# Attention layer: four one-hot buffers instead of two, its group loop re-peeled, and the shared row constants split by lifetime to make room

A Trainium2 kernel in raw Bass, reviewed for correctness before it was run.

## The reference

~~~python
import numpy as np
import jax
import jax.numpy as jnp
def _softmax(x, axis=-1):
    return jax.nn.softmax(x, axis=axis)
def _gelu(x):
    return jax.nn.gelu(x, approximate=True)
def _silu(x):
    return jax.nn.silu(x)
def _sigmoid(x):
    return jax.nn.sigmoid(x)
def _layernorm(x, axis=-1, eps=1e-05):
    m = jnp.mean(x, axis=axis, keepdims=True)
    v = jnp.var(x, axis=axis, keepdims=True)
    return (x - m) / jnp.sqrt(v + eps)
def _scatter_add(tgt, idx, src, axis=0):
    return tgt.at[idx].add(src)
def _segment_sum(src, seg, n):
    return jax.ops.segment_sum(src, seg, n)
kernel_name = 'mk_gnn_preln_d2_gnn_r8_703ef8'
def setup_inputs(seed: int=0):
    np.random.seed(seed)
    _w = jnp.asarray
    def _rec_inputs():
        import jax
        import jax.numpy as jnp
        _gk = jax.random.key(seed)
        x = -0.000124 + 1 * jax.random.normal(jax.random.fold_in(_gk, 1), (6250, 256), jnp.float32)
        _s = jax.random.randint(jax.random.fold_in(_gk, 2), (50000,), 0, 6250, jnp.int32)
        _d = jax.random.randint(jax.random.fold_in(_gk, 3), (50000,), 0, 6250, jnp.int32)
        _loop = jnp.arange(6250, dtype=jnp.int32)
        src = jnp.concatenate([_s, _d, _loop])
        dst = jnp.concatenate([_d, _s, _loop])
        _o = jnp.argsort(dst, stable=True)
        src = src[_o]
        dst = dst[_o]
        edge_weight = jax.random.uniform(jax.random.fold_in(_gk, 12), (106250,), jnp.float32, 0.0, 0.999999)
        return (x, src, dst, edge_weight)
    x, src, dst, edge_weight = _rec_inputs()
    def _L0_gnn_setup():
        import jax, jax.numpy as jnp
        import numpy as np
        N_NODES = 18870
        N_EDGES = 150000
        DIM = 256
        EPS = 1e-05
        def _layer_norm(x, g, b):
            mu = jnp.mean(x, axis=-1, keepdims=True)
            var = jnp.mean(jnp.square(x - mu), axis=-1, keepdims=True)
            return (x - mu) * jax.lax.rsqrt(var + EPS) * g + b
        def _gcn_conv(x, edge_index, edge_weight, W, b):
            n = x.shape[0]
            row, col = (edge_index[0], edge_index[1])
            loop = jnp.arange(n, dtype=row.dtype)
            row = jnp.concatenate([row, loop])
            col = jnp.concatenate([col, loop])
            ew = jnp.concatenate([edge_weight, jnp.ones((n,), dtype=x.dtype)])
            deg = jax.ops.segment_sum(ew, col, num_segments=n)
            dis = jnp.where(deg > 0, jax.lax.rsqrt(jnp.where(deg > 0, deg, 1.0)), 0.0)
            norm = dis[row] * ew * dis[col]
            h = x @ W.T
            msg = h[row] * norm[:, None]
            out = jax.ops.segment_sum(msg, col, num_segments=n)
            return out + b
        def _block(x, edge_index, edge_weight, g, bln, W, b):
            h = _layer_norm(x, g, bln)
            h = _gcn_conv(h, edge_index, edge_weight, W, b)
            h = jax.nn.relu(h)
            return x + h
        key = jax.random.key(seed)
        ks = jax.random.split(key, 8)
        s = 0.05
        return {'x': jax.random.normal(ks[0], (N_NODES, DIM), dtype=jnp.float32), 'edge_index': jax.random.randint(ks[1], (2, N_EDGES), 0, N_NODES, dtype=jnp.int64) if jax.config.jax_enable_x64 else jax.random.randint(ks[1], (2, N_EDGES), 0, N_NODES).astype(jnp.int32), 'edge_weight': jax.random.uniform(ks[2], (N_EDGES,), dtype=jnp.float32), 'ln6_g': jnp.ones((DIM,), jnp.float32), 'ln6_b': jnp.zeros((DIM,), jnp.float32), 'W6': jax.random.normal(ks[3], (DIM, DIM), jnp.float32) * s, 'b6': jnp.zeros((DIM,), jnp.float32), 'ln7_g': jnp.ones((DIM,), jnp.float32), 'ln7_b': jnp.zeros((DIM,), jnp.float32), 'W7': jax.random.normal(ks[4], (DIM, DIM), jnp.float32) * s, 'b7': jnp.zeros((DIM,), jnp.float32), 'Wp': jax.random.normal(ks[5], (DIM, DIM), jnp.float32) * s, 'bp': jnp.zeros((DIM,), jnp.float32)}
    _L0_gnn_all = _L0_gnn_setup()
    _L0_gnn_in = {k: v for k, v in _L0_gnn_all.items() if k in ('ln6_g', 'ln6_b', 'W6', 'b6', 'ln7_g', 'ln7_b', 'W7', 'b7', 'Wp', 'bp')}
    del _L0_gnn_all
    def _L1_gnn_setup():
        import jax, jax.numpy as jnp
        import numpy as np
        N = 1250
        E = 40000
        IN = 256
        H = 4
        C1 = 64
        C2 = 256
        def _segment_softmax(logits, seg, n):
            m = jax.lax.stop_gradient(jax.ops.segment_max(logits, seg, num_segments=n))
            e = jnp.exp(logits - m[seg])
            s = jax.ops.segment_sum(e, seg, num_segments=n)
            return e / (s[seg] + 1e-16)
        def _prelu(x, a):
            return jnp.where(x > 0, x, a * x)
        key = jax.random.key(seed)
        ks = jax.random.split(key, 12)
        g = lambda k, shp: jax.random.normal(k, shp, jnp.float32) * 0.05
        return {'x': jax.random.normal(ks[0], (N, IN), jnp.float32), 'edge_index': jax.random.randint(ks[1], (2, E), 0, N), 'gat_W': g(ks[2], (IN, H * C1)), 'att_src': g(ks[3], (H, C1)), 'att_dst': g(ks[4], (H, C1)), 'gat_bias': jnp.zeros((H * C1,), jnp.float32), 'prelu1_a': jnp.full((H * C1,), 0.25, jnp.float32), 'Wq': g(ks[5], (H * C1, C2)), 'bq': jnp.zeros((C2,), jnp.float32), 'Wk': g(ks[6], (H * C1, C2)), 'bk': jnp.zeros((C2,), jnp.float32), 'Wv': g(ks[7], (H * C1, C2)), 'bv': jnp.zeros((C2,), jnp.float32), 'Wskip': g(ks[8], (H * C1, C2)), 'bskip': jnp.zeros((C2,), jnp.float32), 'prelu2_a': jnp.full((C2,), 0.25, jnp.float32)}
    _L1_gnn_all = _L1_gnn_setup()
    _L1_gnn_in = {k: v for k, v in _L1_gnn_all.items() if k in ('gat_W', 'att_src', 'att_dst', 'gat_bias', 'prelu1_a', 'Wq', 'bq', 'Wk', 'bk', 'Wv', 'bv', 'Wskip', 'bskip', 'prelu2_a')}
    del _L1_gnn_all
    return {'x': x, 'src': src, 'dst': dst, 'edge_weight': edge_weight, 'L0_gnn_ln6_g': _L0_gnn_in['ln6_g'], 'L0_gnn_ln6_b': _L0_gnn_in['ln6_b'], 'L0_gnn_W6': _L0_gnn_in['W6'], 'L0_gnn_b6': _L0_gnn_in['b6'], 'L0_gnn_ln7_g': _L0_gnn_in['ln7_g'], 'L0_gnn_ln7_b': _L0_gnn_in['ln7_b'], 'L0_gnn_W7': _L0_gnn_in['W7'], 'L0_gnn_b7': _L0_gnn_in['b7'], 'L0_gnn_Wp': _L0_gnn_in['Wp'], 'L0_gnn_bp': _L0_gnn_in['bp'], 'L1_gnn_gat_W': _L1_gnn_in['gat_W'], 'L1_gnn_att_src': _L1_gnn_in['att_src'], 'L1_gnn_att_dst': _L1_gnn_in['att_dst'], 'L1_gnn_gat_bias': _L1_gnn_in['gat_bias'], 'L1_gnn_prelu1_a': _L1_gnn_in['prelu1_a'], 'L1_gnn_Wq': _L1_gnn_in['Wq'], 'L1_gnn_bq': _L1_gnn_in['bq'], 'L1_gnn_Wk': _L1_gnn_in['Wk'], 'L1_gnn_bk': _L1_gnn_in['bk'], 'L1_gnn_Wv': _L1_gnn_in['Wv'], 'L1_gnn_bv': _L1_gnn_in['bv'], 'L1_gnn_Wskip': _L1_gnn_in['Wskip'], 'L1_gnn_bskip': _L1_gnn_in['bskip'], 'L1_gnn_prelu2_a': _L1_gnn_in['prelu2_a']}
def reference(x, src, dst, edge_weight, L0_gnn_ln6_g, L0_gnn_ln6_b, L0_gnn_W6, L0_gnn_b6, L0_gnn_ln7_g, L0_gnn_ln7_b, L0_gnn_W7, L0_gnn_b7, L0_gnn_Wp, L0_gnn_bp, L1_gnn_gat_W, L1_gnn_att_src, L1_gnn_att_dst, L1_gnn_gat_bias, L1_gnn_prelu1_a, L1_gnn_Wq, L1_gnn_bq, L1_gnn_Wk, L1_gnn_bk, L1_gnn_Wv, L1_gnn_bv, L1_gnn_Wskip, L1_gnn_bskip, L1_gnn_prelu2_a):
    import jax
    import jax.numpy as jnp
    def _L0_gnn_ref(x, edge_index, edge_weight, ln6_g, ln6_b, W6, b6, ln7_g, ln7_b, W7, b7, Wp, bp):
        import jax, jax.numpy as jnp
        import numpy as np
        N_NODES = 18870
        N_EDGES = 150000
        DIM = 256
        EPS = 1e-05
        def _layer_norm(x, g, b):
            mu = jnp.mean(x, axis=-1, keepdims=True)
            var = jnp.mean(jnp.square(x - mu), axis=-1, keepdims=True)
            return (x - mu) * jax.lax.rsqrt(var + EPS) * g + b
        def _gcn_conv(x, edge_index, edge_weight, W, b):
            n = x.shape[0]
            row, col = (edge_index[0], edge_index[1])
            loop = jnp.arange(n, dtype=row.dtype)
            row = jnp.concatenate([row, loop])
            col = jnp.concatenate([col, loop])
            ew = jnp.concatenate([edge_weight, jnp.ones((n,), dtype=x.dtype)])
            deg = jax.ops.segment_sum(ew, col, num_segments=n)
            dis = jnp.where(deg > 0, jax.lax.rsqrt(jnp.where(deg > 0, deg, 1.0)), 0.0)
            norm = dis[row] * ew * dis[col]
            h = x @ W.T
            msg = h[row] * norm[:, None]
            out = jax.ops.segment_sum(msg, col, num_segments=n)
            return out + b
        def _block(x, edge_index, edge_weight, g, bln, W, b):
            h = _layer_norm(x, g, bln)
            h = _gcn_conv(h, edge_index, edge_weight, W, b)
            h = jax.nn.relu(h)
            return x + h
        x = _block(x, edge_index, edge_weight, ln6_g, ln6_b, W6, b6)
        x = _block(x, edge_index, edge_weight, ln7_g, ln7_b, W7, b7)
        return x @ Wp.T + bp
    def _L1_gnn_ref(x, edge_index, gat_W, att_src, att_dst, gat_bias, prelu1_a, Wq, bq, Wk, bk, Wv, bv, Wskip, bskip, prelu2_a):
        import jax, jax.numpy as jnp
        import numpy as np
        N = 1250
        E = 40000
        IN = 256
        H = 4
        C1 = 64
        C2 = 256
        def _segment_softmax(logits, seg, n):
            m = jax.lax.stop_gradient(jax.ops.segment_max(logits, seg, num_segments=n))
            e = jnp.exp(logits - m[seg])
            s = jax.ops.segment_sum(e, seg, num_segments=n)
            return e / (s[seg] + 1e-16)
        def _prelu(x, a):
            return jnp.where(x > 0, x, a * x)
        n = x.shape[0]
        loops = jnp.arange(n)
        src = jnp.concatenate([edge_index[0], loops])
        dst = jnp.concatenate([edge_index[1], loops])
        h = (x @ gat_W).reshape(n, H, C1)
        a_src = jnp.einsum('nhc,hc->nh', h, att_src)
        a_dst = jnp.einsum('nhc,hc->nh', h, att_dst)
        logits = jax.nn.leaky_relu(a_src[src] + a_dst[dst], negative_slope=0.2)
        alpha = _segment_softmax(logits, dst, n)
        msg = h[src] * alpha[:, :, None]
        x1 = jax.ops.segment_sum(msg, dst, num_segments=n).reshape(n, H * C1) + gat_bias
        x1 = _prelu(x1, prelu1_a)
        q = x1 @ Wq + bq
        k = x1 @ Wk + bk
        v = x1 @ Wv + bv
        s2, d2 = (edge_index[0], edge_index[1])
        scale = 1.0 / jnp.sqrt(jnp.float32(C2))
        logits2 = jnp.einsum('ec,ec->e', q[d2], k[s2]) * scale
        alpha2 = _segment_softmax(logits2, d2, n)
        out = jax.ops.segment_sum(v[s2] * alpha2[:, None], d2, num_segments=n)
        out = out + x1 @ Wskip + bskip
        return _prelu(out, prelu2_a)
    edge_index = jnp.stack([src, dst])
    h = jnp.maximum(_layernorm(x, axis=-1), 0.0)
    x = x + _L0_gnn_ref(h, edge_index, edge_weight, L0_gnn_ln6_g, L0_gnn_ln6_b, L0_gnn_W6, L0_gnn_b6, L0_gnn_ln7_g, L0_gnn_ln7_b, L0_gnn_W7, L0_gnn_b7, L0_gnn_Wp, L0_gnn_bp)
    h = jnp.maximum(_layernorm(x, axis=-1), 0.0)
    x = x + _L1_gnn_ref(h, edge_index, L1_gnn_gat_W, L1_gnn_att_src, L1_gnn_att_dst, L1_gnn_gat_bias, L1_gnn_prelu1_a, L1_gnn_Wq, L1_gnn_bq, L1_gnn_Wk, L1_gnn_bk, L1_gnn_Wv, L1_gnn_bv, L1_gnn_Wskip, L1_gnn_bskip, L1_gnn_prelu2_a)
    return x
_drawn_inputs = setup_inputs
def setup_inputs(seed=0):
    import zlib
    import numpy as np
    out = dict(_drawn_inputs(seed))
    spreads = {'L0_gnn_ln6_g': (1.0, 0.6),
     'L0_gnn_ln6_b': (0.0, 0.1),
     'L0_gnn_b6': (0.0, 0.1),
     'L0_gnn_ln7_g': (1.0, 0.6),
     'L0_gnn_ln7_b': (0.0, 0.1),
     'L0_gnn_b7': (0.0, 0.1),
     'L0_gnn_bp': (0.0, 0.1),
     'L1_gnn_gat_bias': (0.0, 0.1),
     'L1_gnn_prelu1_a': (0.25, 0.6),
     'L1_gnn_bq': (0.0, 2.0),
     'L1_gnn_bk': (0.0, 2.0),
     'L1_gnn_bv': (0.0, 0.1),
     'L1_gnn_bskip': (0.0, 0.1),
     'L1_gnn_prelu2_a': (0.25, 0.6)}
    factors = {'L1_gnn_att_src': 8.0, 'L1_gnn_att_dst': 29.269, 'L1_gnn_Wq': 21.854, 'L1_gnn_Wk': 8.0}
    for name, (base, spread) in spreads.items():
        noise = np.random.default_rng([zlib.crc32(name.encode()), seed]).standard_normal(out[name].shape)
        drawn = base * np.exp(spread * noise) if base else spread * noise
        out[name] = jnp.asarray(drawn.astype(out[name].dtype))
    for name, factor in factors.items():
        out[name] = (out[name] * factor).astype(out[name].dtype)
    return out
~~~

## The kernel before

This version passed the check below.

Parts that the change does not touch are left out, as marked.

~~~python
from contextlib import ExitStack
import concourse.bass as bass
from concourse import mybir
F32 = mybir.dt.float32
I32 = mybir.dt.int32
I16 = mybir.dt.int16
ALU = mybir.AluOpType
ACT = mybir.ActivationFunctionType
P = 128
N = 6250
E = 106250
D = 256
H = 4
HC = D // H
U = 8
GE = U * P
NG = -(-E // GE)
NC = NG * U
NT = -(-N // P)
NP = NT * P
NW = NP + P
ROW = 260
RW = D + 1
AGW = 264
UW = 16
GW = UW * P
NGW = NC // UW
NBW = 4
QW = 4
NLOOP = 8
LN_EPS = 1e-5
BIG = 1.0e30
IOA = bass.IndirectOffsetOnAxis
TW = 6
NCH = -(-NC // P)
TABLE_BITS = (1 << 14) - 1
TABLE_FITS = "the table is worked out from the group's own destinations"
WINDOW_FITS = "a group's windows end less than P nodes after the next group's first node"
class Shared:
    pass
class Tally:
    def __init__(self, eng, sem):
        self.eng, self.sem, self.base, self.k = eng, sem, 0, 0
    def at(self, base):
        self.base, self.k = base, 0
    def chain(self, ins):
        self.k += 1
        ins.then_inc(self.sem, 1)
        self.eng.wait_ge(self.sem, self.base + self.k)
        return ins
def load_pack(nc, m, eng, g):
    both = eng.value_load(m.ctw[0:1, bass.ds(g * TW + TW - 1, 1)]) & TABLE_BITS
    bounded = lambda v, lo, hi: nc.s_assert_within(v, lo, hi, skip_runtime_bounds_check_because=TABLE_FITS)
    return bounded(both & 63, 1, NT), bounded(both >> 6, 0, NT)
def semaphores(nc, c, tag):
# ... lines 56 to 59 left out
    def sem(name):
        sems.append(nc.alloc_semaphore(tag + name))
        return sems[-1]
    c.callback(release)
    return sem
def hold(m, eng):
    eng.sem_inc(m.held[str(eng.engine)], 1)
def window_start(nc, d0, i):
    return nc.s_assert_within(d0 + i * P, 0, NP - 1, skip_runtime_bounds_check_because=WINDOW_FITS)
def load_wide(nc, m, eng, g, keys):
    lim = {"d0": (0, 0, N - 1), "nwin": (1, 1, NT), "base": (2, 0, NGW + NT), "last": (3, 0, N - 1), "xb": (4, 0, NT)}
    return [nc.s_assert_within(eng.value_load(m.ctw[0:1, bass.ds(g * TW + k, 1)]) & TABLE_BITS, lo, hi,
                               skip_runtime_bounds_check_because=TABLE_FITS)
            for k, lo, hi in (lim[n] for n in keys)]
def prepare(nc, m, a):
    TB = 4
    NTB = NGW // TB
    A = 8
    B = P // A
    LB = 7
    NLB = NT // LB
    HG = NGW // 2
    assert NTB * TB == NGW and NLB * LB == NT and HG * 2 == NGW
    with ExitStack() as c:
        sb = lambda n, s, d=F32: c.enter_context(nc.sbuf_tensor("in_" + n, s, d))
        sem = semaphores(nc, c, "in_")
        pt = c.enter_context(nc.psum_tensor("in_ps", [P, 4, 512], F32))
        psW = c.enter_context(nc.psum_tensor("in_psW", [TB * A, 2, 512], F32))
        psX, psD = (c.enter_context(nc.psum_tensor("in_" + n, [P, 512], F32)) for n in ("psX", "psD"))
# ... lines 89 to 124 left out
        WLOADS = ((m.w6, "W6T"), (m.w7, "W7T"), (m.wp, "WpT"), (gw, "gat_W"), (gwT, "gat_WT"), (att, "att"),
                  (wqT, "WqT"), (wkb, "WkTb"), (m.wv, "Wv"), (m.wsk, "Wskip"))
        NWL = len(WLOADS) + 2 + len(m.ROWS) + 1
        ON_ACT = (0, 2, 4, 6)
# ... lines 129 to 139 left out
            nc.gpsimd.memset(zrow[:], 0.0).then_inc(s_set, 1)
            nc.gpsimd.memset(acc[:], 0.0).then_inc(s_set, 1)
            pool.wait_ge(s_acc, 1)
            hold(m, pool)
            for k in range(2):
                pool.wait_ge(s_half[k], 16)
                for g in range(k * HG, k * HG + HG):
                    d0, = load_wide(nc, m, pool, g, ("d0",))
                    to = acc[0:1, bass.ds(d0, P)]
                    y.chain(nc.gpsimd.tensor_tensor(to, to, part[0:1, (g % HG) * P:(g % HG) * P + P], ALU.add))
        @block.sync
        def _(sp):
            sp.dma_start(dstR[:], a["dst_cols"]).then_inc(s_ld, 16)
            with nc.allow_non_contiguous_dma(reason="first destination of each group"):
                sp.dma_start(d0w[0:1, 0:NGW], a["ends"][0:1, :, 0]).then_inc(s_ld, 16)
            sp.dma_start(m.wF[:, 0:NC], a["w_cols"]).then_inc(s_ld, 16)
            sp.dma_start(nxtI[:], a["next_cols"]).then_inc(s_ew, 16)
            sp.dma_start(endI[:], a["ends"].rearrange("k g p -> g k p")).then_inc(s_ew, 16)
            for k, n in enumerate(m.ROWS):
                sp.dma_start(m.rows[:, k, :], a[n].partition_broadcast(P)).then_inc(s_w, 16)
            sp.dma_start(m.srcI[:], a["src_cols"]).then_inc(s_w, 16)
            for t_, n in WLOADS:
                sp.dma_start(t_[:], a[n].rearrange("(k p) n -> p k n", p=P)).then_inc(s_w, 16)
            with nc.allow_non_contiguous_dma(reason="a column of biases"):
                sp.dma_start(bqc[:], a["bq"].rearrange("(k p) -> p k", p=P)).then_inc(s_w, 16)
            sp.dma_start(m.bsk[:], a["bskip"].rearrange("(a n) -> a n", a=1)).then_inc(s_w, 16)
            sp.wait_ge(s_sums, 2)
            with nc.allow_non_contiguous_dma(reason="the blocks of a group's own rows and columns"):
                for gi in range(TB):
                    sp.dma_start(m.wsum.rearrange("(t g a b) -> g a t b", g=TB, a=A, b=B)[gi],
                                 sums[gi * A:gi * A + A, :, gi, :]).then_inc(s_wst, 16)
            sp.wait_ge(s_wst, 16 * TB)
            sp.dma_start(part[:], m.wsum[0:HG * P].rearrange("(a n) -> a n", a=1)).then_inc(s_half[0], 16)
            sp.wait_ge(s_set, 2)
            for t_, n in ((m.t3, AGW), (m.xa, D), (m.sk, D), (m.t2, D), (m.x1, RW), (m.t4, RW), (m.qk, RW)):
                sp.dma_start(t_[NP - P:NW, :].rearrange("(k p) n -> p k n", p=P), zrow[:, :, 0:n]).then_inc(s_st, 16)
            for t_, n in ((m.t1, D), (m.h0, RW)):
                sp.dma_start(t_[NP:NW, :], zrow[:, 0, 0:n]).then_inc(s_st, 16)
# ... lines 178 to 184 left out
            places = m.relrow.rearrange("(c w e) -> w c e", w=P, e=P)
            sp.dma_start(places[:, 0:NC // P, :], rr[:, 0:NC // P, :]).then_inc(s_st, 16)
            sp.dma_start(places[0:NC % P, NC // P, :], rr[0:NC % P, NC // P, :]).then_inc(s_st, 16)
            for j in range(NLB):
                if j in ON_ACT:
                    sp.wait_ge(s_sca, ON_ACT.index(j) + 1)
                else:
                    sp.wait_ge(s_scd, j - (j + 1) // 2 + 1)
                sp.dma_start(rows(m.t1)[:, batch(j), :], h[:, batch(j), :]).then_inc(s_st, 16)
            sp.wait_ge(s_seg, 1)
            sp.dma_start(m.rmask.rearrange("(g e) -> g e", e=3 * (P + 1)), mks[:].rearrange("g k e -> g (k e)")).then_inc(s_st, 16)
            sp.wait_ge(s_st, 16 * (9 + 2 + NLB + 1))
        @block.vector
        def _(dve):
# ... lines 199 to 215 left out
            for t in range(NTB):
# ... lines 217 to 223 left out
                dve.wait_ge(s_v, y.base + y.k)
                nc.vector.tensor_tensor(hi[:, t % 2], hi[:, t % 2], each(m.wF[:, 0:NC], A), ALU.mult).then_inc(s_hi, 1)
            y.chain(nc.vector.memset(zero[:], 0.0))
            y.chain(nc.vector.tensor_tensor(spw[0:1, 0:NGW], d0w[0:1, 1:NGW + 1], d0w[0:1, 0:NGW], ALU.subtract))
# ... lines 228 to 295 left out
            def affine(j):
# ... lines 297 to 299 left out
                nc.vector.tensor_tensor(h[:, batch(j), :], h[:, batch(j), :],
                                        m.row("c6").unsqueeze(1).broadcast_to([P, LB, D]), ALU.add).then_inc(s_gc, 1)
            dve.wait_ge(s_w, 16 * NWL)
            first_stats(0)
            factors(0, 0, s_sd1, s_nm1)
# ... lines 305 to 323 left out
            dve.wait_ge(s_dT, 1)
            nc.vector.tensor_copy(dis[:], psD[:, 0:NT]).then_inc(s_dd, 1)
            dve.wait_ge(s_dd, 1)
            dve.wait_ge(s_gc, NLB)
            for j in range(NLB):
                if j not in ON_ACT:
                    nc.vector.tensor_tensor(h[:, batch(j), :], h[:, batch(j), :],
                                            dis[:, batch(j)].unsqueeze(2).broadcast_to([P, LB, D]), ALU.mult).then_inc(s_scd, 1)
            dve.wait_ge(s_ew, 32)
            rel, lastE = grp(m.relW[:, 0:NC]), grp(m.lastE[:])
# ... lines 334 to 471 left out
def gcn_layer(nc, m, tag, layer):
# ... lines 473 to 475 left out
    LD = 32 if layer == 1 else 48
    ST = 32
    KN = 9 if layer == 1 else 5
    with ExitStack() as c:
        sb = lambda n, s, d=F32: c.enter_context(nc.sbuf_tensor(tag + n, s, d))
        sem = semaphores(nc, c, tag)
        psb = lambda n: c.enter_context(nc.psum_tensor(tag + n, [P, 512], F32))
        G = sb("G", [P, NBW, UW, D])
# ... lines 484 to 548 left out
        def _(dve):
# ... lines 550 to 556 left out
            def node(n, between):
# ... lines 558 to 581 left out
                if layer == 1:
# ... lines 583 to 587 left out
                    y.chain(nc.vector.tensor_tensor(nb[:], nb[:], m.row("g7"), ALU.mult))
                    nc.vector.scalar_tensor_tensor(o2[:], m.row("c7"), dis, nb[:], ALU.mult, ALU.add).then_inc(s_res, 1)
                else:
                    dve.wait_ge(s_var, n + 1)
# ... lines 592 to 617 left out
        def _(pe):
# ... lines 619 to 623 left out
            def multiply(n, r, out, rhs, width, ready, done):
                pe.wait_ge(ready, n + 1)
                hold(m, pe)
                nc.tensor.matmul(out[:, 0:width], lt[:, r, 0:P], rhs[:, 0, 0:width], start=True, stop=False)
                nc.tensor.matmul(out[:, 0:width], lt[:, r, P:2 * P], rhs[:, 1, 0:width], start=False, stop=True).then_inc(done, 1)
            def step(n, j):
                if j == 0:
# ... lines 631 to 673 left out
        def _(act):
# ... lines 675 to 687 left out
            def result(n):
# ... lines 689 to 691 left out
                hold(m, act)
                nc.scalar.activation(t3[:], psG[:, 0:AGW], ACT.Copy, scale=rd[:, 0:1]).then_inc(s_res, 1)
            act.wait_ge(s_zero, 1)
            act.sem_inc(s_ev, 1)
            with act.Fori(0, NGW) as k:
                nwin, past = load_pack(nc, m, act, k)
                base = past + k
                with act.Fori(0, nwin) as i:
# ... lines 700 to 702 left out
                    hold(m, act)
                    nc.scalar.activation(stage[:], ps[:, 0:D], ACT.Copy).then_inc(s_ev, 1)
                    if layer == 2:
                        result(w)
                act.sem_inc(s_done, 1)
            base, = load_wide(nc, m, act, NGW, ("base",))
            node(base)
            if layer == 2:
                result(base)
def gat_layer(nc, m):
    tag = "g3_"
    LD, ST, NQ = 16, 48, UW // QW
    GL = UW * 16
    SW = HC + 1
    with ExitStack() as c:
        sb = lambda n, s, d=F32: c.enter_context(nc.sbuf_tensor(tag + n, s, d))
        sem = semaphores(nc, c, tag)
        psb = lambda n, s: c.enter_context(nc.psum_tensor(tag + n, s, F32))
        G, Gp = sb("G", [P, NBW, UW, AGW]), sb("Gp", [P, 2, UW, AGW])
        oh, ohT = sb("oh", [P, 2, UW, P]), sb("ohT", [P, UW, P])
        relx, relz, scol, stage = sb("relx", [P, UW]), sb("relz", [P, UW]), sb("scol", [P, H]), sb("stage", [P, AGW])
        win, winx, mkr = sb("win", [P, 2, H]), sb("winx", [P, H]), sb("mkr", [H, 2, 3 * (P + 1)])
        relb = sb("relb", [P, 2, UW * P], I16)
        L, F, W, M, W2 = (sb(n, [P, H, UW]) for n in ("L", "F", "W", "M", "W2"))
        T, z, mkx = sb("T", [P, 2, H, UW]), sb("z", [P, H, UW + 1]), sb("mkx", [P, 2, H, UW])
        run, In, Lb, Out = sb("run", [H, P + 1]), sb("In", [H, P]), sb("Lb", [H, P + 1]), sb("Out", [H, P])
        pf, rec, e = sb("pf", [1, H]), sb("rec", [P, AGW]), sb("e", [P, 2, H])
        v, v2, t4, lt, q_ = sb("v", [P, D]), sb("v2", [P, D]), sb("t4r", [P, RW]), sb("lt", [P, 2, P]), sb("q", [P, RW])
        skip = sb("skip", [P, D])
        mx, ls, m2, ab, sm, rs = (sb(n, [P, H]) for n in ("mx", "ls", "m2", "ab", "sm", "rs"))
        psA, psP, ps, psN, psO, psR = (psb("psA", [P, 512]), psb("psP", [P, 512]), psb("ps", [P, 512]), psb("psN", [P, 512]),
                                       psb("psO", [P, 512]), psb("psR", [P, 512]))
        psW, psK = psb("psW", [P, 512]), psb("psK", [P, 512])
        psB = psR[:, 256:256 + 2 * H].rearrange("p (j h) -> p j h", j=2)
        psF = psN[:, 272:272 + H]
        p = psP[:, 0:H * UW].rearrange("p (h u) -> p h u", h=H)
        s_g = [sem(f"gath{b}") for b in range(NBW)]
        s_mk = [sem(f"mk{b}") for b in range(2)]
        s_win = [sem(f"win{b}") for b in range(2)]
        s_rb = [sem(f"rb{b}") for b in range(2)]
        (s_zero, s_relx, s_oh, s_hT, s_pa, s_aq, s_pw, s_agx, s_ev, s_scol, s_pf, s_mkx, s_L, s_F, s_s1, s_rt, s_run, s_Lb, s_In,
         s_s2, s_cpy, s_bt, s_edge, s_W2, s_M, s_z, s_exp, s_lastM, s_gp, s_xch, s_xoh, s_xpa, s_xpu, s_xwin, s_own,
         s_node, s_ex, s_exn, s_e, s_used, s_red, s_x1, s_turn, s_lt, s_prod, s_res, s_st) = (sem(n) for n in (
             "zero", "relx", "oh", "hT", "pa", "aq", "pw", "agx", "ev", "scol", "pf", "mkx", "L", "F", "s1", "rt", "run", "Lb", "In",
             "s2", "cpy", "bt", "edge", "W2", "M", "z", "exp", "lastM", "gp", "xch", "xoh", "xpa", "xpu", "xwin", "own",
             "node", "ex", "exn", "e", "used", "red", "x1", "turn", "lt", "prod", "res", "st"))
        block = c.enter_context(nc.Block())
        heads = lambda t_: t_.rearrange("p u (h c) -> p u h c", h=H)
        uh = lambda t_: t_.rearrange("p h u -> p u h")
        flat = lambda t_: t_.rearrange("p h u -> p (h u)")
        cols = lambda t_, k: t_[:, bass.ds(k * UW, UW)]
        KN = 9
        def passes(eng, body):
            body(0, 0, 0, 0, None)
            with nc.Fori(0, (NGW - 1) // NLOOP, engines=bass.OrderedEngineSet([eng.engine]), hint_back_edge=True) as t:
                past = None
                for j in range(1, NLOOP + 1):
                    past = body(t * NLOOP + j, t * (NLOOP // NBW) + j // NBW, t * (NLOOP // 2) + j // 2, j % NBW, past)
            past = None
            for k in range((NGW - 1) // NLOOP * NLOOP + 1, NGW + 1):
                past = body(k, k // NBW, k // 2, k % NBW, past)
        def parts(k):
            if not isinstance(k, int):
                return True, True, True
            return k < NGW, k >= 1, k + 1 < NGW
        @block.gpsimd
        def _(pool):
            nc.gpsimd.memset(run[:], -BIG)
            nc.gpsimd.memset(Lb[:], -BIG)
            nc.gpsimd.memset(t4[:], 1.0)
            nc.gpsimd.memset(stage[:], 0.0).then_inc(s_zero, 1)
            for g in range(NGW):
                b = g % NBW
                if g >= NBW:
                    pool.wait_ge(s_gp, (g - NBW + 1) * NQ)
                for u in range(UW):
                    pool.indirect_dma_start(G[:, b, u, :], None, m.t3, IOA(ap=m.srcI[:, g * UW + u:g * UW + u + 1],
                                                                           axis=0)).then_inc(s_g[b], 16)
        @block.sync
        def _(sp):
# ... lines 783 to 796 left out
            def places(k, b):
                sp.dma_start(relb[:, b % 2, :], m.relrow[bass.ds(k * (UW * P), UW * P)].partition_broadcast(P)).then_inc(s_rb[b % 2], 16)
            def window(k, r):
                d0, = load_wide(nc, m, sp, k, ("d0",))
                sp.dma_start(win[:, r, :], m.t3[bass.ds(d0, P), ROW:AGW]).then_inc(s_win[r], 16)
            def row_masks(k, r):
                sp.dma_start(mkr[:, r, :], m.rmask[bass.ds(k * (3 * (P + 1)), 3 * (P + 1))].partition_broadcast(H)).then_inc(s_mk[r], 16)
            def body(k, kq, kh, b, past):
                logits, agg, lead = parts(k)
                if lead:
# ... lines 807 to 814 left out
                if logits:
                    d0, = load_wide(nc, m, sp, k, ("d0",))
                    nwin, xb = load_pack(nc, m, sp, k)
                    with sp.If(nwin > 1):
                        with sp.Fori(1, nwin) as i:
                            sp.wait_ge(s_xpa, xb + i)
                            hold(m, sp)
                            sp.dma_start(winx[:], m.t3[bass.ds(window_start(nc, d0, i), P), ROW:AGW]).then_inc(s_xwin, 16)
                if not isinstance(k, int) or k + 2 < NGW:
                    sp.wait_ge(s_s1, k + 1)
# ... lines 825 to 832 left out
                        with sp.Fori(1, nwin) as i:
                            turn(base + i, window_start(nc, d0, i), window_start(nc, d0, i - 1))
            sp.sem_inc(s_xpa, 1)
            sp.sem_inc(s_st, ST)
            for k in range(2):
                places(k, k)
                window(k, k)
            row_masks(0, 0)
            load(0)
            passes(sp, body)
            base, last = load_wide(nc, m, sp, NGW, ("base", "last"))
            store(base, last)
            sp.wait_ge(s_st, (base + 2) * ST)
            hold(m, sp)
        @block.vector
        def _(dve):
            y = Tally(dve, s_node)
            def one_hot(k, b, q):
                if not (isinstance(k, int) and k < 2):
                    dve.wait_ge(s_aq, (k - 2) * NQ + q + 1)
                    hold(m, dve)
                us = slice(q * QW, q * QW + QW)
                nc.vector.tensor_tensor(oh[:, b % 2, us, :], m.iota[:].unsqueeze(1).broadcast_to([P, QW, P]),
                                        relx[:, us].unsqueeze(2).broadcast_to([P, QW, P]), ALU.is_equal).then_inc(s_oh, 1)
            def turned_hot(b, value, q):
                dve.wait_ge(s_rb[b % 2], value)
                hold(m, dve)
                nc.vector.tensor_scalar(ohT[:, q * QW:q * QW + QW, :].rearrange("p u e -> p (u e)"),
                                        relb[:, b % 2, q * QW * P:(q + 1) * QW * P], m.iotap[:, 0:1], None,
                                        ALU.is_equal).then_inc(s_hT, 1)
            def extra_turned(b, i, fill):
                nc.vector.tensor_scalar(ohT[:].rearrange("p u e -> p (u e)"), relb[:, b % 2, :], m.steps[:, bass.ds(i, 1)],
                                        m.iotap[:, 0:1], ALU.subtract, ALU.is_equal).then_inc(s_xoh, 1)
                dve.wait_ge(s_xoh, fill + 1)
                hold(m, dve)
            def extra_hot(k, i, fill, ch):
                nc.vector.tensor_scalar(relz[:], cols(m.relW, k), m.steps[:, bass.ds(i, 1)], None, ALU.subtract).then_inc(s_xch, 1)
                dve.wait_ge(s_xch, ch + 1)
                for u in range(UW):
                    last = nc.vector.tensor_scalar(ohT[:, u, :], m.iota[:], relz[:, u:u + 1], None, ALU.is_equal)
                last.then_inc(s_xoh, 1)
# ... lines 874 to 876 left out
            def node_maxima(n):
# ... lines 878 to 882 left out
                y.k += 1
                nc.vector.tensor_tensor(ls[:], mine[:, :, HC], rec[:, ROW:AGW], ALU.add).then_inc(s_node, 1)
                y.chain(nc.vector.tensor_scalar(mx[:], sums[:, :, HC], 0.0, -BIG, ALU.is_equal, ALU.mult))
                y.k += 1
# ... lines 887 to 891 left out
            def node_factors(n):
# ... lines 893 to 898 left out
                y.chain(nc.vector.reciprocal(rs[:], sm[:]))
                nc.vector.tensor_tensor(e[:], e[:], rs[:].unsqueeze(1).broadcast_to([P, 2, H]), ALU.mult).then_inc(s_e, 1)
            def node_rows(n):
                y.at(n * KN + 8)
# ... lines 903 to 913 left out
            def node_prelu(n):
                dve.wait_ge(s_st, n * ST + ST)
                hold(m, dve)
                nc.vector.scalar_tensor_tensor(t4[:, 0:D], v[:], 0.0, m.row("prelu1"), ALU.min, ALU.mult).then_inc(s_x1, 1)
                dve.wait_ge(s_x1, n * 2 + 1)
                hold(m, dve)
# ... lines 920 to 948 left out
            def weigh(b, q):
                us = slice(q * QW, q * QW + QW)
                part = lambda t_: heads(t_[:, :, 0:ROW])[:, us, :, 0:HC]
                nc.vector.tensor_tensor(part(Gp[:, b % 2]), part(G[:, b]), uh(p)[:, us].unsqueeze(3).broadcast_to([P, QW, H, HC]),
                                        ALU.mult).then_inc(s_gp, 1)
            def body(k, kq, kh, b, past):
                logits, agg, lead = parts(k)
                r = b % 2
# ... lines 957 to 971 left out
                if lead:
                    dve.wait_ge(s_oh, k * NQ + NQ)
                    hold(m, dve)
                    nc.vector.tensor_copy(relx[:], cols(m.relW, k + 1)).then_inc(s_relx, 1)
# ... lines 976 to 1020 left out
                if logits:
# ... lines 1022 to 1024 left out
                    nc.vector.tensor_tensor(T[:], edge.unsqueeze(2).broadcast_to([P, 2, H, UW]),
                                            psB.unsqueeze(3).broadcast_to([P, 2, H, UW]), ALU.add).then_inc(s_edge, 1)
                    dve.wait_ge(s_edge, k + 1)
                    if agg:
# ... lines 1029 to 1043 left out
                if logits:
                    if not (isinstance(k, int) and k < 2):
                        dve.wait_ge(s_aq, (k - 1) * NQ)
                    if agg:
                        dve.wait_ge(s_agx, xb1 + 1)
                    hold(m, dve)
                    nc.vector.tensor_tensor(Gp[:, r, :, ROW:AGW], uh(M[:]),
                                            cols(m.lastE, k).unsqueeze(2).broadcast_to([P, UW, H]), ALU.mult).then_inc(s_lastM, 1)
                    dve.wait_ge(s_exp, k + 1)
                    hold(m, dve)
# ... lines 1054 to 1068 left out
        def _(pe):
            def score(k, kh, b, q):
                if q == 0:
                    pe.wait_ge(s_win[b % 2], kh * 16 + 16)
                pe.wait_ge(s_hT, k * NQ + q + 1)
                hold(m, pe)
                for u in range(q * QW, q * QW + QW):
# ... lines 1076 to 1085 left out
            def node_multiply(n):
# ... lines 1087 to 1091 left out
                for j in range(2):
                    nc.tensor.matmul(psK[:, 0:D], lt[:, j, :], m.wsk[:, j, :], start=(j == 0), stop=False)
                nc.tensor.matmul(psK[:, 0:D], m.ones[0:1, :], m.bsk[:], start=False, stop=True).then_inc(s_prod, 1)
            def body(k, kq, kh, b, past):
                logits, agg, lead = parts(k)
                b1 = (b - 1) % 2
                nwin1, xb1, n1 = 1, 0, 0
                if agg:
                    nwin1, xb1 = past or load_pack(nc, m, pe, k - 1)
                    n1 = xb1 + (k - 1)
                def add(q):
                    if q == 0:
                        pe.wait_ge(s_ev, n1 + 1)
                        pe.wait_ge(s_pw, k)
                    pe.wait_ge(s_gp, (k - 1) * NQ + q + 1)
                    hold(m, pe)
                    for u in range(q * QW, q * QW + QW):
                        if u == UW - 1:
                            pe.wait_ge(s_scol, k)
                            for h in range(H):
                                nc.tensor.matmul(ps[0:1, h * SW:h * SW + SW], scol[:, h:h + 1], stage[:, h * SW:h * SW + SW],
                                                 start=False, stop=False)
                        last = nc.tensor.matmul(ps[:, 0:AGW], oh[:, b1, u, :], Gp[:, b1, u, :], start=(u == 0), stop=(u == UW - 1))
                    last.then_inc(s_aq, 1)
                if agg:
                    pe.wait_ge(s_exp, k)
                    hold(m, pe)
                    nc.tensor.matmul(psF, m.ones[0:1, :], pf[:], start=True, stop=True).then_inc(s_pf, 1)
                    nc.tensor.matmul(psW[:], m.ident[:], m.rows[:, 0:2, :], start=True, stop=True)
                nwin, xb = load_pack(nc, m, pe, k)
                if logits:
                    with pe.If(nwin > 1):
                        with pe.Fori(1, nwin) as i:
                            e0 = xb + i - 1
                            pe.wait_ge(s_xoh, xb + xb1 + i)
                            hold(m, pe)
                            pe.wait_ge(s_xwin, e0 * 16 + 16)
                            hold(m, pe)
                            for u in range(UW):
                                last = nc.tensor.matmul(psA[:, u * H:u * H + H], ohT[:, u, :], winx[:], start=True, stop=True)
                            last.then_inc(s_xpa, 1)
# ... lines 1133 to 1174 left out
        def _(act):
# ... lines 1176 to 1195 left out
            def finish(n):
                act.wait_ge(s_red, n + 1)
                hold(m, act)
                nc.scalar.activation(stage[:], ps[:, 0:AGW], ACT.Copy).then_inc(s_ev, 1)
            def masks(k):
                nc.scalar.activation(mkx[:], m.mk01[:, bass.ds(k, 1)].rearrange("p a j u -> p (a j) u")
                                     .unsqueeze(2).broadcast_to([P, 2, H, UW]), ACT.Copy).then_inc(s_mkx, 1)
            def body(k, kq, kh, b, past):
                logits, agg, lead = parts(k)
                nwin1, xb1, n1 = 1, 0, 0
# ... lines 1206 to 1217 left out
                if logits:
# ... lines 1219 to 1224 left out
                    if not (isinstance(k, int) and k < 2):
                        act.wait_ge(s_aq, (k - 1) * NQ)
                    if agg:
                        act.wait_ge(s_agx, xb1 + 1)
                    hold(m, act)
                    nc.scalar.activation(heads(Gp[:, b % 2, :, 0:ROW])[:, :, :, HC], uh(z[:, :, 0:UW]), ACT.Exp).then_inc(s_pw, 1)
                if agg:
                    act.wait_ge(s_aq, k * NQ)
                    finish(n1)
                if agg:
# ... lines 1235 to 1255 left out
def transformer_layer(nc, m):
    tag = "g4_"
    LD, ST, NQ = 32, 16, UW // QW
    GL = QW * 16
    with ExitStack() as c:
        sb = lambda n, s, d=F32: c.enter_context(nc.sbuf_tensor(tag + n, s, d))
        sem = semaphores(nc, c, tag)
        psb = lambda n, s: c.enter_context(nc.psum_tensor(tag + n, s, F32))
        G = sb("G", [P, NBW, UW, RW])
# ... lines 1265 to 1289 left out
        cols = lambda t_, k: t_[:, bass.ds(k * UW, UW)]
        def passes(eng, body):
            past = None, None
            for k in range(3):
# ... lines 1294 to 1609 left out
        def _(pe):
# ... lines 1611 to 1616 left out
            def node_multiply(n):
# ... lines 1618 to 1621 left out
                last.then_inc(s_prod, 1)
            def body(k, kq, kh, b, past):
                logits, chain, agg, lead = parts(k)
                b2, r, r1 = (b - 2) % NBW, b % 2, (b - 1) % 2
# ... lines 1626 to 1630 left out
                def score(u):
                    if u % QW == 0:
                        pe.wait_ge(s_hT, k * NQ + u // QW + 1)
                    if u >= 2 or not (isinstance(k, int) and k == 0):
                        pe.wait_ge(s_pu, k * UW + u - 1)
                    nc.tensor.matmul(psA[:, u % 2, 0:RW], ohT[:, u, :], win[:, r, :], start=True, stop=True).then_inc(s_pa, 1)
                def add(u):
                    if u % QW == 0:
                        pe.wait_ge(s_gp, (k - 2) * NQ + u // QW + 1)
                    if u == UW - 1:
                        pe.wait_ge(s_ev, n2 + 1)
# ... lines 1642 to 1645 left out
                    if u % QW == QW - 1:
                        last.then_inc(s_aq, 1)
                def row_turn():
                    pe.wait_ge(s_s1, k)
# ... lines 1650 to 1657 left out
                def carry_factor():
                    pe.wait_ge(s_exp, k)
                    hold(m, pe)
                    nc.tensor.matmul(psF, m.ones[0:1, :], p[0:1, r1, UW:UW + 1], start=True, stop=True).then_inc(s_pf, 1)
                if agg:
                    with pe.If(nwin2 < 2):
# ... lines 1664 to 1682 left out
                if logits:
                    with pe.If(nwin > 1):
                        with pe.Fori(1, nwin) as i:
# ... lines 1686 to 1689 left out
                            for u in range(UW):
                                if u >= 2:
                                    pe.wait_ge(s_xpu, e0 * (UW + 1) + u - 1)
                                    hold(m, pe)
                                nc.tensor.matmul(psA[:, u % 2, 0:RW], ohx[:, u, :], winx[:], start=True, stop=True).then_inc(s_xpa, 1)
                            pe.wait_ge(s_xpu, e0 * (UW + 1) + UW)
                            hold(m, pe)
# ... lines 1697 to 1716 left out
        def _(act):
# ... lines 1718 to 1721 left out
            def finish(n, r):
                act.wait_ge(s_x1, n + 1)
                hold(m, act)
                nc.scalar.activation(stage[:], ps[:, r, 0:RW], ACT.Copy).then_inc(s_ev, 1)
            def weigh(us, src, r, s_to):
                for u in us:
                    last = nc.scalar.activation(src[:, u, :], src[:, u, :], ACT.Copy, scale=p[:, r, u:u + 1])
                last.then_inc(s_to, 1)
            def weigh_quad(q, b, r):
                weigh(range(q * QW, q * QW + QW), oh[:, b], r, s_gp)
            def body(k, kq, kh, b, past):
                logits, chain, agg, lead = parts(k)
                b1, r1, r = (b - 1) % 4, (b - 1) % 2, b % 2
# ... lines 1735 to 1754 left out
                if agg:
                    act.wait_ge(s_aq, (k - 1) * NQ)
                    finish(n2, r)
                if agg:
                    with act.If(nwin2 > 1):
                        with act.Fori(1, nwin2) as i:
                            act.wait_ge(s_xoh, xb + nwin - 1 + xb2 + i)
                            hold(m, act)
                            weigh(range(UW), ohx, r, s_xop)
                            node(n2 + i)
                            act.wait_ge(s_agx, xb2 + i + 1)
                            hold(m, act)
                            finish(n2 + i, r)
                return nwin, xb
            act.wait_ge(s_zero, 1)
            act.sem_inc(s_ev, 1)
            passes(act, body)
            base, = load_wide(nc, m, act, NGW, ("base",))
            node(base)
def build(nc, a, out):
    with ExitStack() as c:
        sb = lambda n, s, d=F32: c.enter_context(nc.sbuf_tensor(n, s, d))
        m = Shared()
        m.ROWS = ("g6", "c6", "b6", "g7", "c7", "b7", "bp", "gat_bias", "prelu1", "prelu2", "bv")
        m.ident, m.ones, m.iota = sb("ident", [P, P]), sb("ones", [P, P]), sb("iota", [P, P])
        m.iotap, m.eps = sb("iotap", [P, 1]), sb("eps", [P, 1])
        m.srcI, m.relW = sb("srcI", [P, NC], I32), sb("relW", [P, NC + UW])
        m.mk01, m.mkFL = sb("mk01", [P, NGW, 2, UW]), sb("mkFL", [P, NGW, 2, UW])
        m.steps, m.rcolW = sb("steps", [P, NT]), sb("rcolW", [P, NGW + 1])
        m.ctw = sb("ctw", [1, NGW * TW + TW], I32)
        m.wv, m.wsk = (sb(n, [P, 2, D]) for n in ("wv", "wsk"))
        m.bsk = sb("bsk", [1, D])
        m.rows = sb("rows", [P, len(m.ROWS), D])
        m.row = lambda n: m.rows[:, m.ROWS.index(n), :]
        dram = lambda n, s: nc.dram_tensor(n, s, F32, kind="Internal").ap()
        m.x, m.out = a["x"], out
        m.xa, m.t1, m.t2, m.sk = (dram(n, (NW, D)) for n in ("xa", "t1", "t2", "sk"))
        m.h0, m.x1 = dram("h0", (NW, RW)), dram("x1", (NW, RW))
        m.wsum, m.degd = dram("wsum", (NGW * P,)), dram("degd", (NP,))
        m.t3, m.t4, m.qk = dram("t3", (NW, AGW)), dram("t4", (NW, RW)), dram("qk", (NW, RW))
        m.rmask = dram("rmask", (NGW * 3 * (P + 1),))
        m.relrow = nc.dram_tensor("relrow", (NCH * P * P,), I16, kind="Internal").ap()
        m.held = {str(e.engine): c.enter_context(nc.semaphore(f"held{k}"))
                  for k, e in enumerate((nc.sync, nc.scalar, nc.vector, nc.tensor, nc.gpsimd))}
        with ExitStack() as first:
            sb = lambda n, s, d=F32: first.enter_context(nc.sbuf_tensor(n, s, d))
            m.lastE, m.wF, m.first = sb("lastE", [P, NC]), sb("wF", [P, NC + UW]), sb("first", [P, NT])
            m.w6, m.w7, m.wp = (sb(n, [P, 2, D]) for n in ("w6", "w7", "wp"))
            m.gw, m.wqk, m.bqk = sb("gw", [P, 2, AGW]), sb("wqk", [P, 2, D + 1]), sb("bqk", [1, D + 1])
            prepare(nc, m, a)
            gcn_layer(nc, m, "g1_", 1)
            gcn_layer(nc, m, "g2_", 2)
            gat_layer(nc, m)
        transformer_layer(nc, m)
def kernel(**inputs):
    import numpy as np
    import concourse.bacc as bacc
    from concourse.bass_utils import run_bass_kernel_spmd as run
    i = {k: np.asarray(v) for k, v in inputs.items()}
    L0 = lambda n: i["L0_gnn_" + n]
    L1 = lambda n: i["L1_gnn_" + n]
    pad = NC * P - E
    dst = np.concatenate([np.full(1, -2, np.int32), i["dst"], np.full(pad, -1, np.int32), np.full(1, -3, np.int32)])
    src = np.concatenate([i["src"], np.zeros(pad, np.int32)])
    w = np.concatenate([i["edge_weight"], np.zeros(pad, np.float32)])
    cols = lambda v: np.ascontiguousarray(v.reshape(NGW, P, UW).transpose(1, 0, 2).reshape(P, NC))
    per = lambda v, e: v.reshape(NGW, P, UW)[:, :, e]
    after = per(dst[2:], UW - 1).copy()
    after[:, -1] = -3
    ends = np.stack([per(dst[1:-1], 0), per(dst[1:-1], UW - 1), per(dst[:-2], 0), after])
# ... lines 1825 to 1840 left out
    aps = {k[:-3]: nc.dram_tensor(k, v.shape, mybir.dt.from_np(v.dtype), kind="ExternalInput").ap() for k, v in ins.items()}
    out = nc.dram_tensor("out", (NW, D), F32, kind="ExternalOutput").ap()
# ... lines 1843 to 1845 left out
~~~

## The change

The attention layer's one-hot matrices get four slots instead of two, so the Vector engine can build them up to four groups ahead of the aggregation that consumes them. The group loop now peels groups 0 to 2, so that the rolled body always has a valid slot to wait for. To pay for the extra 16 KiB per partition, the row constants, edge weights and weight matrices that only the convolutions need move into an inner scope. That scope is released before the attention layer allocates its tiles.

~~~diff
--- before.py
+++ after.py
@@ -154,10 +154,10 @@
                 sp.dma_start(d0w[0:1, 0:NGW], a["ends"][0:1, :, 0]).then_inc(s_ld, 16)
             sp.dma_start(m.wF[:, 0:NC], a["w_cols"]).then_inc(s_ld, 16)
             sp.dma_start(nxtI[:], a["next_cols"]).then_inc(s_ew, 16)
             sp.dma_start(endI[:], a["ends"].rearrange("k g p -> g k p")).then_inc(s_ew, 16)
-            for k, n in enumerate(m.ROWS):
-                sp.dma_start(m.rows[:, k, :], a[n].partition_broadcast(P)).then_inc(s_w, 16)
+            for n in m.ROWS:
+                sp.dma_start(m.row(n), a[n].partition_broadcast(P)).then_inc(s_w, 16)
             sp.dma_start(m.srcI[:], a["src_cols"]).then_inc(s_w, 16)
             for t_, n in WLOADS:
                 sp.dma_start(t_[:], a[n].rearrange("(k p) n -> p k n", p=P)).then_inc(s_w, 16)
             with nc.allow_non_contiguous_dma(reason="a column of biases"):
@@ -718,9 +718,9 @@
         sb = lambda n, s, d=F32: c.enter_context(nc.sbuf_tensor(tag + n, s, d))
         sem = semaphores(nc, c, tag)
         psb = lambda n, s: c.enter_context(nc.psum_tensor(tag + n, s, F32))
         G, Gp = sb("G", [P, NBW, UW, AGW]), sb("Gp", [P, 2, UW, AGW])
-        oh, ohT = sb("oh", [P, 2, UW, P]), sb("ohT", [P, UW, P])
+        oh, ohT = sb("oh", [P, NBW, UW, P]), sb("ohT", [P, UW, P])
         relx, relz, scol, stage = sb("relx", [P, UW]), sb("relz", [P, UW]), sb("scol", [P, H]), sb("stage", [P, AGW])
         win, winx, mkr = sb("win", [P, 2, H]), sb("winx", [P, H]), sb("mkr", [H, 2, 3 * (P + 1)])
         relb = sb("relb", [P, 2, UW * P], I16)
         L, F, W, M, W2 = (sb(n, [P, H, UW]) for n in ("L", "F", "W", "M", "W2"))
@@ -752,15 +752,17 @@
         flat = lambda t_: t_.rearrange("p h u -> p (h u)")
         cols = lambda t_, k: t_[:, bass.ds(k * UW, UW)]
         KN = 9
         def passes(eng, body):
-            body(0, 0, 0, 0, None)
-            with nc.Fori(0, (NGW - 1) // NLOOP, engines=bass.OrderedEngineSet([eng.engine]), hint_back_edge=True) as t:
+            past = None
+            for k in range(3):
+                past = body(k, k // NBW, k // 2, k % NBW, past)
+            with nc.Fori(0, (NGW - 4) // NLOOP, engines=bass.OrderedEngineSet([eng.engine]), hint_back_edge=True) as t:
                 past = None
-                for j in range(1, NLOOP + 1):
+                for j in range(3, NLOOP + 3):
                     past = body(t * NLOOP + j, t * (NLOOP // NBW) + j // NBW, t * (NLOOP // 2) + j // 2, j % NBW, past)
             past = None
-            for k in range((NGW - 1) // NLOOP * NLOOP + 1, NGW + 1):
+            for k in range((NGW - 4) // NLOOP * NLOOP + 3, NGW + 1):
                 past = body(k, k // NBW, k // 2, k % NBW, past)
         def parts(k):
             if not isinstance(k, int):
                 return True, True, True
@@ -847,13 +849,13 @@
         @block.vector
         def _(dve):
             y = Tally(dve, s_node)
             def one_hot(k, b, q):
-                if not (isinstance(k, int) and k < 2):
-                    dve.wait_ge(s_aq, (k - 2) * NQ + q + 1)
+                if not (isinstance(k, int) and k < NBW):
+                    dve.wait_ge(s_aq, (k - NBW) * NQ + q + 1)
                     hold(m, dve)
                 us = slice(q * QW, q * QW + QW)
-                nc.vector.tensor_tensor(oh[:, b % 2, us, :], m.iota[:].unsqueeze(1).broadcast_to([P, QW, P]),
+                nc.vector.tensor_tensor(oh[:, b % NBW, us, :], m.iota[:].unsqueeze(1).broadcast_to([P, QW, P]),
                                         relx[:, us].unsqueeze(2).broadcast_to([P, QW, P]), ALU.is_equal).then_inc(s_oh, 1)
             def turned_hot(b, value, q):
                 dve.wait_ge(s_rb[b % 2], value)
                 hold(m, dve)
@@ -1110,9 +1112,9 @@
                             pe.wait_ge(s_scol, k)
                             for h in range(H):
                                 nc.tensor.matmul(ps[0:1, h * SW:h * SW + SW], scol[:, h:h + 1], stage[:, h * SW:h * SW + SW],
                                                  start=False, stop=False)
-                        last = nc.tensor.matmul(ps[:, 0:AGW], oh[:, b1, u, :], Gp[:, b1, u, :], start=(u == 0), stop=(u == UW - 1))
+                        last = nc.tensor.matmul(ps[:, 0:AGW], oh[:, (b - 1) % NBW, u, :], Gp[:, b1, u, :], start=(u == 0), stop=(u == UW - 1))
                     last.then_inc(s_aq, 1)
                 if agg:
                     pe.wait_ge(s_exp, k)
                     hold(m, pe)
@@ -1774,19 +1776,20 @@
 def build(nc, a, out):
     with ExitStack() as c:
         sb = lambda n, s, d=F32: c.enter_context(nc.sbuf_tensor(n, s, d))
         m = Shared()
-        m.ROWS = ("g6", "c6", "b6", "g7", "c7", "b7", "bp", "gat_bias", "prelu1", "prelu2", "bv")
+        m.ROWS = ("gat_bias", "prelu1", "prelu2", "bv", "g6", "c6", "b6", "g7", "c7", "b7", "bp")
+        m.LATER = 4
         m.ident, m.ones, m.iota = sb("ident", [P, P]), sb("ones", [P, P]), sb("iota", [P, P])
         m.iotap, m.eps = sb("iotap", [P, 1]), sb("eps", [P, 1])
         m.srcI, m.relW = sb("srcI", [P, NC], I32), sb("relW", [P, NC + UW])
         m.mk01, m.mkFL = sb("mk01", [P, NGW, 2, UW]), sb("mkFL", [P, NGW, 2, UW])
         m.steps, m.rcolW = sb("steps", [P, NT]), sb("rcolW", [P, NGW + 1])
         m.ctw = sb("ctw", [1, NGW * TW + TW], I32)
         m.wv, m.wsk = (sb(n, [P, 2, D]) for n in ("wv", "wsk"))
         m.bsk = sb("bsk", [1, D])
-        m.rows = sb("rows", [P, len(m.ROWS), D])
-        m.row = lambda n: m.rows[:, m.ROWS.index(n), :]
+        m.rows = sb("rows", [P, m.LATER, D])
+        m.row = lambda n: m.rows[:, m.ROWS.index(n), :] if n in m.ROWS[:m.LATER] else m.early[:, m.ROWS.index(n) - m.LATER, :]
         dram = lambda n, s: nc.dram_tensor(n, s, F32, kind="Internal").ap()
         m.x, m.out = a["x"], out
         m.xa, m.t1, m.t2, m.sk = (dram(n, (NW, D)) for n in ("xa", "t1", "t2", "sk"))
         m.h0, m.x1 = dram("h0", (NW, RW)), dram("x1", (NW, RW))
@@ -1797,14 +1800,18 @@
         m.held = {str(e.engine): c.enter_context(nc.semaphore(f"held{k}"))
                   for k, e in enumerate((nc.sync, nc.scalar, nc.vector, nc.tensor, nc.gpsimd))}
         with ExitStack() as first:
             sb = lambda n, s, d=F32: first.enter_context(nc.sbuf_tensor(n, s, d))
-            m.lastE, m.wF, m.first = sb("lastE", [P, NC]), sb("wF", [P, NC + UW]), sb("first", [P, NT])
-            m.w6, m.w7, m.wp = (sb(n, [P, 2, D]) for n in ("w6", "w7", "wp"))
+            m.lastE = sb("lastE", [P, NC])
             m.gw, m.wqk, m.bqk = sb("gw", [P, 2, AGW]), sb("wqk", [P, 2, D + 1]), sb("bqk", [1, D + 1])
-            prepare(nc, m, a)
-            gcn_layer(nc, m, "g1_", 1)
-            gcn_layer(nc, m, "g2_", 2)
+            with ExitStack() as convolutions:
+                sb = lambda n, s, d=F32: convolutions.enter_context(nc.sbuf_tensor(n, s, d))
+                m.early = sb("early", [P, len(m.ROWS) - m.LATER, D])
+                m.wF, m.first = sb("wF", [P, NC + UW]), sb("first", [P, NT])
+                m.w6, m.w7, m.wp = (sb(n, [P, 2, D]) for n in ("w6", "w7", "wp"))
+                prepare(nc, m, a)
+                gcn_layer(nc, m, "g1_", 1)
+                gcn_layer(nc, m, "g2_", 2)
             gat_layer(nc, m)
         transformer_layer(nc, m)
 def kernel(**inputs):
     import numpy as np
~~~

## The check

The check is the build for the chip, then a run in the instruction-level simulator with its race detector on. The run must end, and the outputs must be finite and agree with the reference within bounds. The ways it can end:

A. it passes
B. a data race: two accesses to the same memory (SBUF, PSUM or DRAM) that nothing orders, a PSUM bank conflict among them
C. a semaphore race: a wait that different increments can meet, or an increment or clear that is not ordered with a wait and can change what the wait sees
D. deadlock or hang: instructions wait on each other for ever, whether the build finds the cycle, the simulator stops, or the run times out
E. NaN or inf turns up in an output or on the way
F. wrong values: finite, but they differ from the reference by more than the check allows
G. a read of memory that was never written or still holds another tile's data, or an access out of bounds
H. the build refuses the kernel: no space, an operand or instruction that the hardware rules do not allow, or a check of the builder such as low-precision accumulation
I. the chip stops the program with an error

## The review, before the run

Constants: `NC` = 832, `NGW` = 52, `NBW` = 4, `NQ` = 4, `NT` = 49.

**SBUF space.** Persistent tiles now take about 32.5 KB per partition and `lastE/gw/wqk/bqk` 8.5 KB. The attention tiles take about 166.9 KB with `oh` at 32 KiB. The total is about 207.9 KB, against roughly 212.9 KB usable (the Trainium skill, "SBUF — State Buffer"). The old version needed about 208.4 KB. During the convolutions the total is unchanged. Safe.

**Row split.** `m.row(n)` picks `rows` for the first four names and `early` for the other seven. There are still 11 loads, so `NWL` holds. `gat_bias`, `prelu1`, `prelu2` and `bv` survive into the later layers. `matmul(psW[:], m.ident[:], m.rows[:, 0:2, :])` now reads other constants; no visible line reads `psW`, which looks like a filler product. No visible attention line uses `m.first`, `m.wF` or `w6/w7/wp`.

**`oh` ring.** `one_hot(k)` waits for `(k - NBW) * NQ + q + 1`, which is quad q of group k-4, the last reader of slot k%4. The PE reads slot `(b - 1) % NBW`, which is (k-1)%4. The first rolled body is k=3; if it builds group 4, it waits for at least 1. This is consistent, provided the hidden call passes `b + 1`.

**Edges lost by the looser wait.** Writes to `Gp` have their own waits: `s_aq, (k - 1) * NQ` and `s_agx`. Bodies 51 and 52 have no lead, so they passed before without any one-hot wait of their own. The node reads of `ps` must therefore be ordered separately. Low risk.

**Trip counts.** The old loop covered k = 1..48, with 49..52 as Python integers. The new loop has (52-4)//8 = 6 trips with j = 3..10, so it covers k = 3..50 and leaves 51 and 52. `kq`, `kh` and `b` stay correct. `parts` returns all True for a symbolic k, which is right up to 50: logits, agg and lead (51 < 52) all hold.

**Sync prefetch, the least trusted place.** The guard is `if not isinstance(k, int) or k + 2 < NGW:`. With k = 50 now symbolic, the guard passes although 50 + 2 = 52 is not below 52. Formerly k = 50 was a Python integer and was skipped. The start-up fills groups 0 and 1, so the hidden lines almost surely call `places(k + 2, ...)` and `window(k + 2, ...)`. The sync engine then fetches group 52, which does not exist.

- `relrow` has 7·16384 = 114688 elements and the fetch ends at 108544, so it is in bounds. Only the first 106496 elements are ever written, so this fetch reads unwritten DRAM.
- `ctw` has an entry for 52. If its `d0` is at most N-1, the `t3` window ends by row 6377 of 6400.
- The data lands in `relb[:, 0]` and `win[:, 0]`. Group 51 uses slot 1, so the values should never be used.
- The DMAs add 16 each to `s_rb[0]` and `s_win[0]`. The last waits on these are for group 50 (26·16 = 416), while the totals reach 432. No wait on these two semaphores asks for the last 16.

The sync queue ends with `sp.wait_ge(s_st, (base + 2) * ST)`, which is on another semaphore. A DMA's landing is known through its full semaphore count (the Trainium skill, "DMA: Bandwidth & Descriptors"), and nothing waits for that count of these two transfers. The `release` callback then gives back the layer's semaphores, presumably clearing them, with no wait on the two last increments themselves. The next layer may also reuse both the semaphores and the SBUF bytes. A race detector should report the semaphore first. A data race on `relb`/`win` bytes, or a complaint about unwritten DRAM, would have the same cause.

**Numerics.** Unchanged. Deadlock: the waits only got looser.

Chances: A 0.25, B 0.14, C 0.45, D 0.02, E 0.01, F 0.03, G 0.08, H 0.02, I 0.00.

Forecast: C.

## The result

The version read memory that it had not written, or went out of bounds.

~~~text
RuntimeError: Attempt to read data for DRAM tensor relrow accessed memory that's uninitialized
~~~

## The repair

A later version passed the same check. Against the failing version:

~~~diff
--- before.py
+++ after.py
@@ -750,24 +750,24 @@
         heads = lambda t_: t_.rearrange("p u (h c) -> p u h c", h=H)
         uh = lambda t_: t_.rearrange("p h u -> p u h")
         flat = lambda t_: t_.rearrange("p h u -> p (h u)")
         cols = lambda t_, k: t_[:, bass.ds(k * UW, UW)]
         KN = 9
         def passes(eng, body):
             past = None
             for k in range(3):
                 past = body(k, k // NBW, k // 2, k % NBW, past)
-            with nc.Fori(0, (NGW - 4) // NLOOP, engines=bass.OrderedEngineSet([eng.engine]), hint_back_edge=True) as t:
+            with nc.Fori(0, (NGW - 6) // NLOOP, engines=bass.OrderedEngineSet([eng.engine]), hint_back_edge=True) as t:
                 past = None
                 for j in range(3, NLOOP + 3):
                     past = body(t * NLOOP + j, t * (NLOOP // NBW) + j // NBW, t * (NLOOP // 2) + j // 2, j % NBW, past)
             past = None
-            for k in range((NGW - 4) // NLOOP * NLOOP + 3, NGW + 1):
+            for k in range((NGW - 6) // NLOOP * NLOOP + 3, NGW + 1):
                 past = body(k, k // NBW, k // 2, k % NBW, past)
         def parts(k):
             if not isinstance(k, int):
                 return True, True, True
             return k < NGW, k >= 1, k + 1 < NGW
         @block.gpsimd
         def _(pool):
             nc.gpsimd.memset(run[:], -BIG)
             nc.gpsimd.memset(Lb[:], -BIG)
~~~

## Which parts matter

Each of these was run through the same check:

- only the part of the repair at lines 759 to 759 (from `with nc.Fori(0, (NGW - 4) // NLOOP, engines=bass.OrderedEngineSet([eng`) of the failing version: deadlocked ("DeadlockException: Deadlock detected! / simulate(): machine quiescent with 5 timeline(s) still parked — deadlock: /   core 0 I-11046: parked on SemWait { wait: SyncWait { sync_type: semaphore, id: 143, ant_name: Some("g3_gp"), wait_mode: sem_ge_imm, wait_value: Some(176), wait_reg: None }, receive_overhead_ns: 8 }")
- only the part of the repair at lines 764 to 764 (from `for k in range((NGW - 4) // NLOOP * NLOOP + 3, NGW + 1):`) of the failing version: read memory that it had not written, or went out of bounds, as before

## Why

The fault is the new loop bound in `passes`, together with a guard in the sync engine's body that only works for Python integers.

**Trips.** `NGW` is 52 and `NLOOP` is 8. The old loop ran `(NGW - 1) // NLOOP` = 6 trips with j = 1..8, so its rolled groups were 1..48. The change peels groups 0..2 and runs `(NGW - 4) // NLOOP` = 6 trips with j = 3..10. The rolled groups become 3..50. The last trip, t = 5 with j = 10, is k = 50.

**Guard.** The sync engine decides whether to look two groups ahead with `if not isinstance(k, int) or k + 2 < NGW:`. A rolled k is not an `int`, so the test is always true in the loop. That is sound only while the largest rolled k is at most 49. Before the change it was 48, and 50 was a Python integer for which 52 < 52 is false. Now the body for k = 50 goes ahead.

**The read.** The calls under the guard are left out above. The start-up runs `places(k, k)` and `window(k, k)` for k = 0 and 1, so the look-ahead is by two and k = 50 fetches group 52. `places` reads `m.relrow[bass.ds(k * (UW * P), UW * P)]`, which is elements 106496..108543. `relrow` has 7 * 128 * 128 = 114688 elements, so this is in bounds. The two writes in `prepare` fill 6 * 16384 elements and then 64 * 128 more, which is 0..106495. The fetch starts at the first element never written, which fits the message about `relrow`.

**Repair.** The new line `(NGW - 6) // NLOOP` gives 5 trips, rolled groups 3..42. The tail line starts at 5 * 8 + 3 = 43, so 43..52 are Python integers and the guard skips 50 again. The read is never issued, so this is a cure. Any bound that keeps rolled k at 49 or below would keep this read out, provided the tail starts where the loop ends; `(NGW - 5) // NLOOP` is also 5 (not run).

**The parts decide.**
- With the tail line alone, the loop still has 6 trips and still reaches k = 50, so the same kind of failure returns.
- With the loop line alone, the rolled groups end at 42 and the tail starts at 6 * 8 + 3 = 51, so groups 43..50 are skipped by all engines that use `passes`.

That second version deadlocked. The gather queue on the Pool engine does not use `passes`; it walks all 52 groups. Its wait `(g - NBW + 1) * NQ` equals 176 at g = 47. The increments come from the Vector engine's `weigh`, four for each group; its calls are left out above. Bodies 0 to 42 give at most 43 * 4 = 172. In code order body 51 comes next, and its waits are written in the group number. The Tensor engine's `pe.wait_ge(s_exp, k)` there asks for 51, while the 43 bodies so far account for 43. The Vector engine's `dve.wait_ge(s_aq, (k - 1) * NQ)` there asks for 200, while the Tensor engine's bodies up to 42 give 42 * 4 = 168. So 176 is not reached. Which wait parked each of the other four timelines is not shown.

So the loop line removes the bad read, and the tail line keeps every group covered. Both are needed.

**Not involved.** The four-slot `oh`, its wait, the split of `m.rows` and the inner `convolutions` scope stay as they were in the version that passed.

The evidence does not settle whether the stray increments on `s_rb` and `s_win` would also have been reported, since the run stopped first.

## On a chip

The code suggests little direct harm: the fetch is in bounds, and its bytes go to slot 0 for group 52, for which `parts` gives no logits. No visible wait asks for the stray DMAs' last counts on `s_rb[0]` and `s_win[0]`. Nothing was run on a chip.

## The review in hindsight

The review named the cause and chose another letter. It found that k = 50 had become symbolic, that the guard passes, and that group 52 is fetched. It even wrote "Only the first 106496 elements are ever written, so this fetch reads unwritten DRAM."

The step that went wrong is "A race detector should report the semaphore first." The order of events was not checked. The read happens when the DMA for k = 50 executes, while the layer is still running. The release of the layer's semaphores and the reuse of its SBUF come only after the block ends. A check on unwritten memory therefore fires before any complaint that is raised when the release runs.

The review also let "the values should never be used" soften the finding. The run shows that the read itself is refused, whether or not anything consumes the data. With its own arithmetic in hand, the review should have put most of its weight on G instead of 0.08.

## What to carry to other kernels

When a rolled loop's start or trip count is moved, work out the largest rolled index again and put it through every look-ahead in the body. A guard of the form `not isinstance(k, int) or ...` does nothing inside the loop, so something else, here the loop bound, must keep the look-ahead in range. Change the trip count and the start of the tail together; here either one alone still failed. When one cause could trip several checks, order them by when they execute: here the read of unwritten DRAM stopped the run, though no group uses the data.
